# A change to a kernel

A Trainium2 kernel in raw Bass. Each change is traced through the code before it is run; then its result is given, and at the end why.

## The inputs

From the reference program:

~~~python
kernel_name = 'mk_sandwich_d1_jaxref_r4_a33b64'
~~~

The reference program's inputs, by name, type and shape:

~~~text
L0_attn_x: float32 [2, 1024, 512]
L0_attn_Wq: float32 [512, 512]
L0_attn_Wk: float32 [512, 512]
L0_attn_Wv: float32 [512, 512]
L0_attn_Wb: float32 [512, 16]
L0_attn_Wo: float32 [512, 512]
L0_attn_conv_q: float32 [4]
L0_attn_conv_k: float32 [4]
L0_attn_conv_v: float32 [4]
L0_attn_onorm_w: float32 [32]
L0_ffn_router_w: float32 [32, 512]
L0_ffn_e_bias: float32 [32]
L0_ffn_W_gate: float32 [32, 512, 256]
L0_ffn_W_up: float32 [32, 512, 256]
L0_ffn_W_down: float32 [32, 256, 512]
L0_ffn_shared_gate: float32 [512, 512]
L0_ffn_shared_up: float32 [512, 512]
L0_ffn_shared_down: float32 [512, 512]
~~~

## The kernel

This version passes the check below. Parts that the changes do not touch are left out, as marked.

~~~python
from contextlib import ExitStack
import concourse.bass as bass
from concourse import mybir
F32 = mybir.dt.float32
BF16 = mybir.dt.bfloat16
I32 = mybir.dt.int32
U32 = mybir.dt.uint32
ALU = mybir.AluOpType
ACT = mybir.ActivationFunctionType
AX_X = mybir.AxisListType.X
P = 128
B, SEQ, D = 2, 1024, 512
H, DK = 16, 32
TT = 128
STEPS = SEQ // TT
KT = D // P
CT = H * DK // P
HT = P // DK
CH = 32
HB = CH // 2
J = TT // CH
COLS = B * TT
I8 = CT * B
G = I8 * J
TAPS = 4
HALO = TAPS - 1
NE, EI = 32, 256
# ... lines 28 to 31 left out
NTOK = B * SEQ
CAP = -(-5 * NTOK // (4 * NE))
# ... lines 34 to 38 left out
PIECES = dict(X=1, H=1, O=1, G=4, P=12, W=8, E=8, F=8, V=4, Y=4)
BANKS = dict(X=2, H=2, O=2, G=4, P=6, W=2, E=2, F=2, V=1, Y=1)
FILL = ["BXRWW", "WWW", "WWW", "PP", "GPP", "GFF", "GFF", "GFF", "FFPP", "HPP", "PP", "VVVV", "YYYY", "PP", "", "EEEEOEEEE"]
FILLS = {0: ["BGGGGXPPPPPPPPPPPP"],
         STEPS: ["RWWW", "WWW", "WW", "F", "FF", "F", "F", "FF", "FH", "VV", "V", "V", "", "Y", "", "YYYOEEEE"], STEPS + 1: ["RWWWWWWWWeeeeFFFFFFFFHVVVVrYYYYEEEEEEEE"]}
# ... lines 44 to 79 left out
class Ring:
    def __init__(self, banks, filled, freed):
        self.banks, self.filled, self.freed = banks, filled, freed
    def bank(self, *job):
        return self.banks[JOBS[job] % RING]
    def wait_free(self, pe, *job):
        if JOBS[job] >= RING:
            pe.wait_ge(self.freed[JOBS[job] % RING], JOBS[job] // RING)
# ... lines 88 to 93 left out
def step_part(nc, ctx, dram, shared):
# ... lines 95 to 100 left out
    wring, ident, eps_ln, iota_e = shared["wring"], shared["ident"], shared["eps_ln"], shared["iota_e"]
    before, ones, slots_i, spare, tile_1, token = (shared[n] for n in ("before", "ones", "slots_i", "spare", "tile_1", "token"))
    route_m, pick_of, w_part = shared["route_m"], shared["pick_of"], shared["w_part"]
    ffn_w, late = shared["ffn_w"], shared["late"]
    wqkv = wring[:, :].rearrange("p (s k n) -> p s k n", s=3, k=KT)
    wb = sb("wb", [P, KT, H])
    wb_h = sb("wb_h", [P, KT, H])
    wo = sb("wo", [P, CT, D])
    wr = sb("wr", [P, KT, 4 * NE])
    sg_w, su_w, sd_w = (ffn_w[:, n * KT * FF:(n + 1) * KT * FF].rearrange("p (k n) -> p k n", k=KT) for n in range(3))
# ... lines 111 to 124 left out
    xnT = sb("xnT", [P, KT, COLS])
# ... lines 126 to 128 left out
    b16 = sb("b16", [H, COLS])
    beta = sb("beta", [P, CH])
    kqs = [sb(f"kq{n}", [P, G, 2, CH]) for n in range(2)]
    q_sq = sb("q_sq", [P, I8 * TT])
    k_tok = sb("k_tok", [P, G, DK])
    v_toks = [sb(f"v_tok{n}", [P, G, DK]) for n in range(2)]
# ... lines 135 to 137 left out
    knorm_tok = sb("knorm_tok", [P, G])
# ... lines 139 to 145 left out
    invT = sb("invT", [P, G, CH])
    grams = sb("grams", [P, 3, G, CH])
# ... lines 148 to 154 left out
    hT, sh_h = (late[:, n * KT * COLS:(n + 1) * KT * COLS].rearrange("p (k c) -> p k c", k=KT) for n in range(2))
    acc_sb = late[:, 2 * KT * COLS:2 * KT * COLS + B * D].rearrange("p (b d) -> p b d", b=B)
# ... lines 157 to 177 left out
    banks = [ctx.enter_context(nc.psum_tensor(f"bank{n}", [P, 512], F32)) for n in range(8)]
    ring = Ring(banks[:RING], [sem(f"filled{n}") for n in range(RING)], [sem(f"freed{n}") for n in range(RING)])
# ... lines 180 to 216 left out
    ds_done = sem("ds_done")
    state_ready = sem("state_ready")
# ... lines 219 to 243 left out
    def _(sp):
        sp.dma_start(x_in[:, :, :], x[:, 0:TT, :].rearrange("b p d -> p b d")).then_inc(x_loaded, 16)
        sp.dma_start(wqkv[:, 1, :, :], Wk.rearrange("(k p) n -> p k n", p=P)).then_inc(proj_in[1], 16)
        for n, w in ((1, conv_k), (0, conv_q), (2, conv_v)):
            sp.dma_start(taps[:, n, :], w.rearrange("(o n) -> o n", o=1).to_broadcast([P, TAPS])).then_inc(taps_in, 16)
        for n, w in ((0, Wq), (2, Wv)):
            sp.dma_start(wqkv[:, n, :, :], w.rearrange("(k p) n -> p k n", p=P)).then_inc(proj_in[n], 16)
# ... lines 251 to 275 left out
        sp.dma_start(h_d[NTOK:NTOK + CAP, :], acc_sb[0:CAP, 0, :]).then_inc(acc_out, 16)
        sp.dma_start(acc_d[NTOK:NTOK + CAP, :], acc_sb[0:CAP, 0, :]).then_inc(acc_out, 16)
# ... lines 278 to 286 left out
        for s in range(STEPS + 2):
# ... lines 288 to 293 left out
            if s == 2:
                for t in range(STEPS):
                    sp.dma_start(side_d[0:NTOK, :].rearrange("(b t p) d -> t p b d", p=TT, b=B)[t], acc_sb[:, :, :]).then_inc(side_zero, 16)
                sp.dma_start(side_d[NTOK:NTOK + CAP, :], acc_sb[0:CAP, 0, :]).then_inc(side_zero, 16)
            if 0 <= s - 2 < STEPS:
                rows(s - 2)
            if 0 < s - 1 < STEPS:
                load_residual(s - 1)
            if 0 <= s - 3:
                shared_out(s - 3)
        sp.wait_ge(rows_out, 32 * STEPS)
        sp.wait_ge(acc_out, 32 + 16 * (STEPS - 1))
        sp.wait_ge(side_zero, 16 * (STEPS + 1))
    @block.gpsimd
    def _(pool):
        g = nc.gpsimd
        g.memset(eps_ln[:, :], LN_EPS)
        g.memset(ident[:, :], 0.0).then_inc(first_go, 1)
        pool.wait_ge(first_go, 1)
        g.affine_select(out=ident[:, :], in_=ident[:, :], compare_op=ALU.not_equal, fill=1.0,
                        base=0, pattern=[[-1, P]], channel_multiplier=1).then_inc(first_consts, 1)
        g.memset(headsm[:, :], 0.0)
        g.memset(upto[:, :], 1.0)
        g.memset(pre[:, :, :, 0:HALO], 0.0)
        g.memset(state[0][:, :, :], 0.0)
        g.memset(eps_l2[:, :], L2_EPS)
        g.memset(eps_rms[:, :], RMS_EPS * DK * L2_EPS)
        g.iota(iota_g[:, :], pattern=[[1, NG]], base=0, channel_multiplier=0, allow_small_or_imprecise_dtypes=True)
        g.iota(iota_e[:, :], pattern=[[1, NE]], base=0, channel_multiplier=0, allow_small_or_imprecise_dtypes=True)
        g.memset(before[:, :], 1.0)
        g.memset(ones[:, :], 1.0)
        g.iota(slots_i[:, :], pattern=[[1, CAP]], base=0, channel_multiplier=0, allow_small_or_imprecise_dtypes=True)
        g.iota(spare[:, :], pattern=[[0, 1]], base=NTOK + P, channel_multiplier=1, allow_small_or_imprecise_dtypes=True)
        g.iota(tile_1[:, :], pattern=[[1, NT]], base=1, channel_multiplier=0, allow_small_or_imprecise_dtypes=True)
        g.iota(token[:, :], pattern=[[0, 1]], base=0, channel_multiplier=1, allow_small_or_imprecise_dtypes=True)
        g.memset(acc_sb[:, :, :], 0.0).then_inc(consts_go, 1)
        pool.wait_ge(consts_go, 1)
        made = [1]
        def alone(ins):
            made[0] += 1
            ins.then_inc(consts_go, 1)
            pool.wait_ge(consts_go, made[0])
        for n in range(HT):
            alone(g.memset(headsm[quad(n), quad(n)], 1.0 / DK))
            alone(g.affine_select(out=upto[quad(n), :], in_=upto[quad(n), :], compare_op=ALU.is_ge, fill=0.0,
                                  base=0, pattern=[[1, CH]], channel_multiplier=-1))
        g.affine_select(out=before[:, :], in_=before[:, :], compare_op=ALU.is_gt, fill=0.0,
                        base=0, pattern=[[1, P]], channel_multiplier=-1).then_inc(consts, 1)
        pool.wait_ge(wb_in, 16)
        for kt in range(KT):
            ins = g.tensor_copy(wb_h[:, kt, :].rearrange("p (a c) -> p a c", c=CT), wb[:, kt, :].rearrange("p (c a) -> p a c", c=CT))
        ins.then_inc(heads_ready, 1)
    @block.tensor
    def _(pe):
        te = nc.tensor
        def turn_x(s):
            pe.wait_ge(xn_ready, s + 1)
            for n in range(2):
                ring.wait_free(pe, "X", s, n)
                bank = ring.bank("X", s, n)
                for k in range(2):
                    for b in range(B):
                        kt = 2 * n + k
                        m = te.transpose(bank[:, k * COLS + b * TT:k * COLS + (b + 1) * TT], x_in[:, b, kt * P:(kt + 1) * P], ident[:, :])
                m.then_inc(ring.full("X", s, n), 1)
        def betas(s):
            pe.wait_ge(heads_ready, 1)
            pe.wait_ge(xnT_ready, 2 * (s + 1))
            if s > 1:
                pe.wait_ge(o_out, J * (s - 1))
            for kt in range(KT):
                m = te.matmul(ps_c[1][0:H, COLS:2 * COLS], wb_h[:, kt, :], xnT[:, kt, :], start=(kt == 0), stop=(kt == KT - 1))
            m.then_inc(beta_done, 1)
        def project(s, n, c):
            w, half = (1, 0, 2)[n // 2], n % 2
            if c == 0:
                pe.wait_ge(xnT_ready, 2 * (s + 1))
                pe.wait_ge(proj_in[w], 16)
                ring.wait_free(pe, "P", s, n)
            bank = ring.bank("P", s, n)
            ct = 2 * half + c
            for kt in range(KT):
                m = te.matmul(bank[:, c * COLS:(c + 1) * COLS], wqkv[:, w, kt, ct * P:(ct + 1) * P], xnT[:, kt, :],
                              start=(kt == 0), stop=(kt == KT - 1))
            if c == 1:
# ... lines 379 to 384 stand in the diff
            for i in range(I8):
                for hh in range(HT):
                    m = te.matmul(bank[quad(hh), i * 64:(i + 1) * 64], kq[quad(hh), i * J + j, 0, :], kq[quad(hh), i * J + j, :, :].rearrange("p a c -> p (a c)"),
                                  start=True, stop=True)
            m.then_inc(ring.full("G", s, j), 1)
        def core(s, fill):
            kq, gram_q = kqs[s % 2], 1 + s % 2
            for j in range(J):
# ... lines 393 to 398 stand in the diff
                    for hh in range(HT):
                        m = te.matmul(here[quad(hh), i * 64:(i + 1) * 64], now[quad(hh), i, :], kq[quad(hh), i * J + j, :, :].rearrange("p a c -> p (a c)"),
                                      start=(i == 0), stop=False, skip_group_check=True)
                m.then_inc(ks_done, 1)
                fill(4 * j)
                if j == 0:
                    pe.wait_ge(beta_ready, min(s + 2, STEPS))
                    if s >= 2:
                        pe.wait_ge(score_ready, s - 1)
# ... lines 408 to 413 stand in the diff
                        m = te.matmul(aside[quad(hh), i * DK:(i + 1) * DK], invT[quad(hh), i * J + j, :], resid[quad(hh), i, :], start=True, stop=True)
                m.then_inc(solved, 1)
                fill(4 * j + 1)
                pe.wait_ge(unew_ready, J * s + j + 1)
                if J * s + j < J * STEPS - 1:
                    for i in range(I8):
                        for hh in range(HT):
                            m = te.matmul(aside[quad(hh), i * DK:(i + 1) * DK], k_tok[quad(hh), i * J + j, :], unew[quad(hh), i, :], start=True, stop=True)
                    m.then_inc(ds_done, 1)
                fill(4 * j + 2)
                for i in range(I8):
                    for hh in range(HT):
                        m = te.matmul(here[quad(hh), i * 64 + DK:(i + 1) * 64], unew[quad(hh), i, :], grams[quad(hh), gram_q, i * J + j, :],
# ... lines 427 to 432 stand in the diff
        def output_squares(s):
            pe.wait_ge(sums_ready, s + 1)
            for half in range(2):
                ring.wait_free(pe, "O", s, half)
                bank = ring.bank("O", s, half)
                for c in range(2):
                    cols = slice((2 * half + c) * COLS, (2 * half + c + 1) * COLS)
                    m = te.matmul(bank[:, c * COLS:(c + 1) * COLS], headsm[:, :], o_r[:, cols], start=True, stop=True)
                m.then_inc(ring.full("O", s, half), 1)
        def out_proj(s, b, ct):
            if ct == 0:
                pe.wait_ge(on_ready, s + 1)
                pe.wait_ge(wo_scaled, 1)
                ring.wait_free(pe, "W", s, b)
            bank = ring.bank("W", s, b)
            m = te.matmul(bank[:, :], o_ch[:, ct * B + b, :], wo[:, ct, :], start=(ct == 0), stop=(ct == CT - 1))
            if ct == CT - 1:
                m.then_inc(ring.full("W", s, b), 1)
        def turn_h(s):
            if s == STEPS - 1:
                stay_awake(4)
            pe.wait_ge(h_ready, s + 1)
            for n in range(2):
                ring.wait_free(pe, "H", s, n)
                bank = ring.bank("H", s, n)
                for k in range(2):
                    for b in range(B):
                        kt = 2 * n + k
                        m = te.transpose(bank[:, k * COLS + b * TT:k * COLS + (b + 1) * TT], h[:, b, kt * P:(kt + 1) * P], ident[:, :])
                m.then_inc(ring.full("H", s, n), 1)
        def router(s):
            pe.wait_ge(small_in, 16 * SMALL)
            pe.wait_ge(hT_ready, 2 * (s + 1))
            pe.wait_ge(beta_ready, min(s + 4, STEPS))
            pe.wait_ge(o_out, J * min(s + 2, STEPS))
            for b in range(B):
                for kt in range(KT):
                    m = te.matmul(ps_c[1][:, b * P:(b + 1) * P], hT[:, kt, b * TT:(b + 1) * TT], wr[:, kt, :], start=(kt == 0), stop=(kt == KT - 1))
            m.then_inc(score_done, 1)
        def shared_up(s, section, a, q):
            half, w = "EF".index(section), (sg_w, su_w)[a]
            if q == 0:
                pe.wait_ge(weights_in, 16 * 4)
                pe.wait_ge(hT_ready, 2 * (s + 1))
                ring.wait_free(pe, section, s, a)
            bank = ring.bank(section, s, a)
            c = q // 2
            ft = 2 * half + c
            for kt in range(2 * (q % 2), 2 * (q % 2) + 2):
                m = te.matmul(bank[:, c * COLS:(c + 1) * COLS], w[:, kt, ft * P:(ft + 1) * P], hT[:, kt, :], start=(kt == 0), stop=(kt == KT - 1))
            if q == 3:
                m.then_inc(ring.full(section, s, a), 1)
        def shared_down(s, section, ft):
            b = "VY".index(section)
            if ft == 0:
                pe.wait_ge(hid_ready, s + 1)
                ring.wait_free(pe, section, s, 0)
            bank = ring.bank(section, s, 0)
            m = te.matmul(bank[:, :], sh_h[:, ft, b * TT:(b + 1) * TT], sd_w[:, ft, :], start=(ft == 0), stop=(ft == FT - 1))
            if ft == FT - 1:
                m.then_inc(ring.full(section, s, 0), 1)
        def fill_for(body):
            slots = pieces_of(body)
            def fill(at):
                for c, step, n in slots[at]:
                    if c == "B":
                        betas(step)
                    elif c in "Rr":
                        router(step)
                    elif c == "X":
                        turn_x(step)
                    elif c == "H":
                        turn_h(step)
                    elif c == "O":
                        output_squares(step)
                    elif c == "G":
                        gram(step, n)
                    elif c == "P":
                        project(step, n // 2, n % 2)
                    elif c == "W":
# ... lines 513 to 530 left out
    def _(act):
        sc_e = nc.scalar
        class Steps:
            count = 0
        def link(ins):
            Steps.count += 1
            ins.then_inc(act_step, 1)
            act.wait_ge(act_step, Steps.count)
        def end_steps():
            act.sem_clear(act_step)
            Steps.count = 0
# ... lines 542 to 551 left out
        def take_x(s):
            for n in range(2):
                ring.wait_full(act, "X", s, n)
                link(sc_e.activation(xnT[:, 2 * n:2 * n + 2, :], ring.bank("X", s, n)[:, :].rearrange("p (k c) -> p k c", k=2), ACT.Copy))
                release("X", s, n)
                act.sem_inc(xnT_ready, 1)
        def take_beta(s):
# ... lines 559 to 561 left out
            link(sc_e.activation(b16[:, :], ps_c[1][0:H, COLS:2 * COLS], ACT.Exp, scale=-1.0))
            link(sc_e.activation(b16[:, :], b16[:, :], ACT.Ln, bias=1.0))
            sc_e.activation(b16[:, :], b16[:, :], ACT.Exp, scale=-1.0).then_inc(beta_ready, 1)
        def take_projection(s, n):
# ... lines 566 to 574 left out
            bank = ring.bank("P", s, n)[:, :].rearrange("p (i t) -> p i t", t=TT)
            sc_e.activation(pre[:, w, 4 * half:4 * half + 4, HALO:], bank, ACT.Copy)
            link(sc_e.activation(cv[:, w, 4 * half:4 * half + 4, :], bank, ACT.Copy, scale=taps[:, w, TAPS - 1:TAPS]))
# ... lines 578 to 593 left out
        def take_new(s, j):
            act.wait_ge(solved, J * s + j + 1)
            sc_e.activation(unew[:, :, :], ps_c[(j + 1) % 2][:, 0:256].rearrange("p (i d) -> p i d", d=DK), ACT.Copy).then_inc(unew_ready, 1)
        def take_output(s, j):
            act.wait_ge(o_done, J * s + j + 1)
# ... lines 599 to 602 left out
        def output_norm(s):
            ring.wait_full(act, "O", s, 1)
            for half in range(2):
                part = o_r[:, half * 512:(half + 1) * 512]
                ring.wait_full(act, "O", s, half)
                link(sc_e.activation(part, ring.bank("O", s, half)[:, :], ACT.Ln, bias=eps_rms[:, 0:1]))
# ... lines 609 to 611 left out
        def take_h(s):
            for n in range(2):
                ring.wait_full(act, "H", s, n)
                link(sc_e.activation(hT[:, 2 * n:2 * n + 2, :], ring.bank("H", s, n)[:, :].rearrange("p (k c) -> p k c", k=2), ACT.Copy))
# ... lines 616 to 623 left out
        def scale_y(s):
# ... lines 625 to 627 left out
            for b in range(B):
                link(sc_e.activation(x2[:, b, :], ring.bank("W", s, b)[:, :], ACT.Identity, bias=shift[:, 1, b:b + 1], scale=rs[:, 1, b:b + 1]))
# ... lines 630 to 636 left out
        def gate_factor(s, half):
            section = "EF"[half]
            ring.wait_full(act, section, s, 0)
            sigmoid(sh_h[:, 2 * half:2 * half + 2, :], ring.bank(section, s, 0)[:, :].rearrange("p (f c) -> p f c", f=2)).then_inc(gate_sig, 1)
        def take_shared(s, b):
# ... lines 642 to 645 left out
            link(sc_e.activation(acc_sb[:, b, :], ring.bank("VY"[b], s, 0)[:, :], ACT.Copy))
# ... lines 647 to 754 left out
    def _(dve):
        v = nc.vector
        class Steps:
            count = 0
        def link(ins):
            Steps.count += 1
            ins.then_inc(dve_step, 1)
            dve.wait_ge(dve_step, Steps.count)
        def end_steps():
            dve.sem_clear(dve_step)
            Steps.count = 0
# ... lines 766 to 825 left out
        def masks(s, j):
            ring.wait_full(dve, "G", s, j)
            bank = ring.bank("G", s, j)[:, :].rearrange("p (i a c) -> p a i c", i=I8, a=2)
            both = grams[:, 0:2 + s % 2:1 + s % 2, :, :].rearrange("p a (i j) c -> p j a i c", j=J)[:, j]
            link(v.tensor_tensor(both, bank, upto[:, :].rearrange("p (a i c) -> p a i c", i=1, a=1).to_broadcast([P, 2, I8, CH]), ALU.mult))
            dve.sem_inc(ring.free("G", s, j), 1)
# ... lines 832 to 846 left out
        def scale_v(s):
# ... lines 848 to 850 left out
            link(v.tensor_tensor(v_tok[:, :, :], v_tok[:, :, :], knorm_tok[:, :].rearrange("p (g o) -> p g o", o=1).to_broadcast([P, G, DK]), ALU.mult))
# ... lines 852 to 874 left out
        def hidden_gate(s, half):
# ... lines 876 to 878 left out
            link(v.tensor_tensor(out, ring.bank(*gate)[:, :], out, ALU.mult))
            dve.sem_inc(ring.free(*gate), 1)
        def hidden_up(s, half):
# ... lines 882 to 884 left out
            link(v.tensor_tensor(out, ring.bank(*up)[:, :], out, ALU.mult))
# ... lines 886 to 888 left out
        def residual(s, j):
            dve.wait_ge(ks_done, J * s + j + 1)
            link(v.transpose(resid[:, :, :], ps_c[j % 2][:, :].rearrange("p (i a c) -> p i a c", a=2, c=CH)[:, :, 0, :]))
            v.tensor_tensor(resid[:, :, :], resid[:, :, :], v_toks[s % 2][:, :, :].rearrange("p (i j) d -> p j i d", j=J)[:, j], ALU.subtract).then_inc(resid_ready, 1)
        def next_state(s, j):
            now, new = state[j % 2], state[(j + 1) % 2]
            dve.wait_ge(ds_done, J * s + j + 1)
# ... lines 896 to 903 left out
        def rows_moments(s):
            for b in range(B):
                ring.wait_full(dve, "W", s, b)
            moments(1, s, [ring.bank("W", s, b)[:, :] for b in range(B)])
# ... lines 908 to 915 left out
        def one_hot(dst, index, iota, n, m, count, width):
            t = hot[:, 0:m * count * width].rearrange("p (m k e) -> p m k e", m=m, k=count)
            link(v.tensor_tensor(t, iota[:, :].rearrange("p (a b e) -> p a b e", a=1, b=1).to_broadcast([P, m, count, width]),
                                 index[:, 0:m, n, 0:count].rearrange("p m (k o) -> p m k o", o=1).to_broadcast([P, m, count, width]), ALU.is_equal))
# ... lines 920 to 986 left out
        for j in range(J):
# ... lines 988 to 1116 left out
def expert_part(nc, ctx, dram, shared):
# ... lines 1118 to 1122 left out
    wring, ident, eps, iota_e = shared["wring"], shared["ident"], shared["eps_ln"], shared["iota_e"]
    before, ones, slots_i, spare, tile_1, token = (shared[n] for n in ("before", "ones", "slots_i", "spare", "tile_1", "token"))
# ... lines 1125 to 1128 left out
    SLOTS = 8
    TURNS_E = NE // SLOTS
# ... lines 1131 to 1134 left out
    per_expert = 3 * EI * KT
# ... lines 1136 to 1139 left out
    sg_w, su_w, sd_w = (ffn_w[:, n * KT * FF:(n + 1) * KT * FF].rearrange("p (k n) -> p k n", k=KT) for n in range(3))
    hT, sh_h = (late[:, n * KT * COLS:(n + 1) * KT * COLS].rearrange("p (k c) -> p k c", k=KT) for n in range(2))
    acc_sb = late[:, 2 * KT * COLS:2 * KT * COLS + B * D].rearrange("p (b d) -> p b d", b=B)
    hid_f = sh_h[:, 2:4, :]
    w_gate = [w[:, 0:1024].rearrange("p (k i) -> p k i", k=KT) for w in slots]
    w_up = [w[:, 1024:2048].rearrange("p (k i) -> p k i", k=KT) for w in slots]
# ... lines 1146 to 1150 left out
    at_slot = sb("at_slot", [P, NT, TOPK, CAP], BF16)
# ... lines 1152 to 1154 left out
    row_i = sb("row_i", [P, NE], I32)
    slot_w = sb("slot_w", [P, NE])
    gidx = [sb(f"gidx{q}", [P, 1], I32) for q in range(XG)]
    sidx = [sb(f"sidx{q}", [P, 1], I32) for q in range(4)]
    xg = [sb(f"xg{q}", [P, D]) for q in range(4)]
    xg += [chosen[:, 4 * q:4 * q + 4, :, :].rearrange("p t k e -> p (t k e)") for q in range(4)]
    xgT = [sb(f"xgT{q}", [P, KT, P]) for q in range(2)]
    sg = [sb(f"sg{q}", [P, 2, CAP]) for q in range(2)]
    hid = [sb(f"hid{q}", [P, 2, CAP]) for q in range(2)]
# ... lines 1164 to 1188 left out
    w_in = [sem(f"w_in{q}") for q in range(SLOTS)]
# ... lines 1190 to 1199 left out
    sidx_ready = sem("sidx_ready")
# ... lines 1201 to 1203 left out
    r_in = sem("r_in")
    acc_in = [sem(f"acc_in{n}") for n in range(STEPS)]
    z_in = sem("z_in")
    z_stats = sem("z_stats")
    z_rstd = sem("z_rstd")
    z_shifts = sem("z_shifts")
    z_norm = sem("z_norm")
    z_first = sem("z_first")
    z_out = sem("z_out")
    dve_chain = sem("dve_chain")
    act_chain = sem("act_chain")
    pool_passed = sem("pool_passed")
    block = ctx.enter_context(nc.Block())
    acc_t = acc_d[0:NTOK, :].rearrange("(p t b) d -> t p b d", p=P, b=B)
    side_t = side_d[0:NTOK, :].rearrange("(p t b) d -> t p b d", p=P, b=B)
    out_t = out.rearrange("b s d -> (b s) d").rearrange("(p t b) d -> t p b d", p=P, b=B)
    tile_in = [a_in[n // ZR][:, n % ZR, :, :] for n in range(STEPS)]
    other_in = [slots[ZQ + n // ZR][:, (n % ZR) * B * D:(n % ZR + 1) * B * D].rearrange("p (b d) -> p b d", b=B) for n in range(STEPS)]
    def over_experts(eng, step, done=0):
        for q in range(done, SLOTS):
            step(q, q)
        with eng.Fori(1, TURNS_E - 1) as r:
            for q in range(SLOTS):
                step(SLOTS * r + q, q)
        for q in range(SLOTS):
            step(NE - SLOTS + q, q)
    def since(eng, semaphore, e, count, each=1):
        if not (isinstance(e, int) and count <= 0):
            eng.wait_ge(semaphore, each * count)
    def to_side(e, q):
        return q % 2 == 1
    def wait_added(eng, e, q):
        if to_side(e, q):
            eng.wait_ge(added_side, 16 * (e // 2 + 1) if isinstance(e, int) else 8 * (e - q) + 16 * (q // 2 + 1))
        else:
            eng.wait_ge(added, 16 * (e // 2 + 1) if isinstance(e, int) else 8 * (e - q) + 16 * (q // 2 + 1))
    @block.sync
    def _(sp):
        def load(e, q):
            since(sp, y_done, e, e - SLOTS + 1)
            sp.dma_start(w_gate[q], W_gate.rearrange("e (p k) i -> e p k i", k=KT)[e]).then_inc(w_in[q], 16)
            sp.dma_start(w_up[q], W_up.rearrange("e (p k) i -> e p k i", k=KT)[e]).then_inc(w_in[q], 16)
            sp.dma_start(w_down[q], W_down.rearrange("e (k p) d -> e p k d", p=P)[e]).then_inc(w_in[q], 16)
            if isinstance(e, int) and e >= NE - SLOTS:
                sp.dma_start(r_all[:, 2 * q:2 * q + 2, :], x2_d.rearrange("(p t) d -> p t d", p=P)[:, 2 * q:2 * q + 2, :]).then_inc(r_in, 16)
        for q in EARLY:
            load(q, q)
        for n in range(FIRST):
            sp.wait_ge(gathered[n], 16)
        sp.wait_ge(ffn_out, B)
        sp.dma_start(acc_d[0:NTOK, :].rearrange("(b t p) d -> t p b d", p=TT, b=B)[STEPS - 1], acc_sb[:, :, :]).then_inc(ffn_stored, 16)
        sp.wait_ge(ffn_down, B)
        load(4, 4)
        sp.wait_ge(ffn_stored, 16)
        load(3, 3)
        load(5, 5)
        over_experts(sp, load, SLOTS)
        sp.wait_ge(y_done, NE)
        wait_added(sp, NE - 2, SLOTS - 2)
        for n in range(2):
            sp.dma_start(other_in[n], acc_t[n]).then_inc(acc_in[n], 16)
        wait_added(sp, NE - 1, SLOTS - 1)
        for n in range(STEPS):
            sp.dma_start(tile_in[n], side_t[n]).then_inc(side_in[n], 16)
            if n + 2 < STEPS:
                sp.dma_start(other_in[n + 2], acc_t[n + 2]).then_inc(acc_in[n + 2], 16)
        for n in range(STEPS):
            sp.wait_ge(z_first, n + 1)
            sp.dma_start(out_t[n], tile_in[n]).then_inc(z_out, 16)
        sp.wait_ge(z_out, 16 * STEPS)
    @block.gpsimd
    def _(pool):
        g = nc.gpsimd
        for q in range(2):
            ins = g.memset(xgT[q][:, :, :], 0.0)
        ins.then_inc(padded, 1)
        def gather(e, q):
            since(pool, turned, e, e - XG + 1)
            g.tensor_copy(gidx[q % XG][0:CAP, :], row_i[0:CAP, bass.ds(e, 1)]).then_inc(gidx_ready, 1)
            pool.wait_ge(gidx_ready, e + 1)
# ... lines 1284 to 1291 stand in the diff
                pool.wait_ge(ffn_stored, 16)
            rows = side_d if to_side(e, q) else acc_d
            done = added_side if to_side(e, q) else added
            if not (isinstance(e, int) and e < 2):
                wait_added(pool, e - 2, (q - 2) % SLOTS)
            pool.sem_inc(pool_passed, 1)
            g.indirect_dma_start(out=rows[:, :], out_offset=bass.IndirectOffsetOnAxis(ap=sidx[q % 4][0:CAP, 0:1], axis=0),
                                 in_=ys[q % 4][0:CAP, :], in_offset=None, compute_op=ALU.add).then_inc(done, 16)
        AHEAD = 5
        def step(e, q):
            gather(e, q)
            if not (isinstance(e, int) and e < AHEAD):
                scatter(e - AHEAD, (q - AHEAD) % SLOTS)
        pool.wait_ge(rows_ready, 1)
        over_experts(pool, step)
        for e in range(NE - AHEAD, NE):
            scatter(e, e % SLOTS)
        for n in range(STEPS):
            pool.wait_ge(side_in[n], 16)
            pool.wait_ge(acc_in[n], 16)
            g.tensor_tensor(tile_in[n], tile_in[n], other_in[n], ALU.add).then_inc(z_in, 1)
    @block.tensor
    def _(pe):
        te = nc.tensor
        masks = route_m[:, :, :, :].rearrange("p b t e -> p (b t e)")
        te.matmul(ps_p[:, :], before[:, :], masks, start=True, stop=False, skip_group_check=True)
        for n in range(1, NT):
            m = te.matmul(ps_p[:, n * NE:], ones[:, :], masks[:, 0:(NT - n) * NE], start=False, stop=(n == NT - 1), skip_group_check=True)
        m.then_inc(counted, 1)
        def shared_up(a):
            w = (sg_w, su_w)[a]
            for c in range(2):
                for kt in range(KT):
                    m = te.matmul(ps_x[a][:, c * COLS:(c + 1) * COLS], w[:, kt, (2 + c) * P:(3 + c) * P], hT[:, kt, :], start=(kt == 0), stop=(kt == KT - 1))
            m.then_inc(ffn_up, 1)
        def shared_down(b):
            pe.wait_ge(ffn_hid, 1)
            for ft in range(FT):
                m = te.matmul(ps_y[b][:, :], sh_h[:, ft, b * TT:(b + 1) * TT], sd_w[:, ft, :], start=(ft == 0), stop=(ft == FT - 1))
            m.then_inc(ffn_down, 1)
        for a in range(2):
            shared_up(a)
        for n in range(1):
            te.matmul(ps_g[0][:, :], ident[:, :], sd_w[:, n, :], start=True, stop=True)
        pe.wait_ge(facts_ready, 1)
        pe.wait_ge(token_facts, 1)
        for t in range(NT):
            if t % QT == 0:
                pe.wait_ge(slots_ready, t // QT + 1)
            for k in range(TOPK):
                m = te.matmul(ps_t[0:CAP, 0:FACTS * NE], at_slot[:, t, k, :], fact[:, t, k, :, :].rearrange("p f e -> p (f e)"),
                              start=(t == 0 and k == 0), stop=(t == NT - 1 and k == TOPK - 1))
        m.then_inc(table_done, 1)
        for b in range(B):
            shared_down(b)
        def turn(e, q):
            x = xg[q % XG][0:CAP, :].rearrange("c (p k) -> c k p", k=KT)
            pe.wait_ge(gathered[q % XG], 16 * (e // XG + 1) if isinstance(e, int) else 2 * (e - q) + 16)
            since(pe, xgT_ready, e, e - 1)
            for k in range(KT):
                m = te.transpose(ps_x[q % 2][:, k * P:k * P + CAP], x[:, k, :], ident[0:CAP, 0:CAP])
            m.then_inc(turned, 1)
        def gate_up(e, q):
            pe.wait_ge(w_in[q], 48 * (e // SLOTS + 1) if isinstance(e, int) else 6 * (e - q) + 48)
            pe.wait_ge(xgT_ready, e + 1)
            since(pe, hid_ready, e, e - 1)
            for a, w in enumerate((w_gate[q], w_up[q])):
                for i in range(2):
                    for k in range(KT):
                        m = te.matmul(ps_g[q % 2][:, (2 * a + i) * P:(2 * a + i + 1) * P], w[:, k, i * P:(i + 1) * P], xgT[q % 2][:, k, :],
                                      start=(k == 0), stop=(k == KT - 1))
            m.then_inc(gu_done, 1)
        def down(e, q):
            pe.wait_ge(hid_ready, e + 1)
            since(pe, ys_ready, e, e - 1)
            for i in range(2):
                m = te.matmul(ps_y[q % 2][0:CAP, :], hid[q % 2][:, i, :], w_down[q][:, i, :], start=(i == 0), stop=(i == 1))
            m.then_inc(y_done, 1)
        def step(e, q):
            turn(e, q)
            if not (isinstance(e, int) and e < 2):
                down(e - 2, (q - 2) % SLOTS)
# ... lines 1374 to 1376 left out
        down(NE - 2, SLOTS - 2)
        down(NE - 1, SLOTS - 1)
    @block.scalar
    def _(act):
        sc_e = nc.scalar
        def rows(e, q):
            act.wait_ge(turned, e + 1)
            since(act, gu_done, e, e - 1)
            sc_e.activation(xgT[q % 2][:, :, 0:CAP], ps_x[q % 2][:, :].rearrange("p (k c) -> p k c", k=KT)[:, :, 0:CAP], ACT.Copy).then_inc(xgT_ready, 1)
        def gate(e, q):
            act.wait_ge(gu_done, e + 1)
            s = sg[q % 2][:, :, :]
            sc_e.activation(s, ps_g[q % 2][:, 0:2 * P].rearrange("p (i c) -> p i c", i=2)[:, :, 0:CAP], ACT.Exp, scale=-1.0).then_inc(act_chain, 1)
# ... lines 1390 to 1394 left out
        def step(e, q):
            rows(e, q)
            if not (isinstance(e, int) and e < 1):
                gate(e - 1, (q - 1) % SLOTS)
# ... lines 1399 to 1415 left out
        gate(NE - 1, SLOTS - 1)
# ... lines 1417 to 1433 left out
    def _(dve):
        v = nc.vector
        class Steps:
            count = 0
        def link(ins):
            Steps.count += 1
            ins.then_inc(dve_chain, 1)
            dve.wait_ge(dve_chain, Steps.count)
        def end_steps():
            dve.sem_clear(dve_chain)
            Steps.count = 0
# ... lines 1445 to 1453 left out
        def slots_of(n):
            part = slice(n * QT, (n + 1) * QT)
            v.tensor_tensor(at_slot[:, part, :, :], slot[:, part, :].rearrange("p t (k o) -> p t k o", o=1).to_broadcast([P, QT, TOPK, CAP]),
                            slots_i[:, :].rearrange("p (a b c) -> p a b c", a=1, b=1).to_broadcast([P, QT, TOPK, CAP]), ALU.is_equal).then_inc(slots_ready, 1)
# ... lines 1458 to 1468 left out
        link(v.tensor_copy(table[0:CAP, :, :], ps_t[0:CAP, 0:FACTS * NE].rearrange("p (f e) -> p f e", e=NE)))
        t_ = table[0:CAP, :, :]
        link(v.scalar_tensor_tensor(out=row_f[0:CAP, :], in0=t_[:, 3, :], scalar=float(P), in1=t_[:, 4, :], op0=ALU.mult, op1=ALU.add))
        link(v.tensor_scalar(tmp_f[0:CAP, :], t_[:, 3, :], 0.0, None, ALU.is_equal))
        link(v.scalar_tensor_tensor(out=row_f[0:CAP, :], in0=tmp_f[0:CAP, :], scalar=spare[0:CAP, 0:1], in1=row_f[0:CAP, :], op0=ALU.mult, op1=ALU.add))
        v.tensor_scalar(row_i[0:CAP, :], row_f[0:CAP, :], float(-P), None, ALU.add).then_inc(rows_ready, 1)
        link(v.tensor_tensor(slot_w[0:CAP, :], t_[:, 1, :], t_[:, 2, :], ALU.add))
        link(v.tensor_tensor(slot_w[0:CAP, :], slot_w[0:CAP, :], t_[:, 0, :], ALU.add))
        end_steps()
        def gate(e, q):
            dve.wait_ge(sg_ready, e + 1)
            since(dve, y_done, e, e - 1)
            gates = ps_g[q % 2][:, :].rearrange("p (a i c) -> p a i c", a=2, i=2)[:, :, :, 0:CAP]
# ... lines 1482 to 1484 left out
        def weigh(e, q):
            dve.wait_ge(y_done, e + 1)
            if not (isinstance(e, int) and e < 4):
                wait_added(dve, e - 4, (q - 4) % SLOTS)
            v.tensor_scalar(ys[q % 4][0:CAP, :], ps_y[q % 2][0:CAP, :], slot_w[0:CAP, bass.ds(e, 1)], None, ALU.mult).then_inc(ys_ready, 1)
        def step(e, q):
            if not (isinstance(e, int) and e < 1):
                gate(e - 1, (q - 1) % SLOTS)
            if not (isinstance(e, int) and e < 2):
                weigh(e - 2, (q - 2) % SLOTS)
        over_experts(dve, step)
        gate(NE - 1, SLOTS - 1)
        weigh(NE - 2, SLOTS - 2)
        weigh(NE - 1, SLOTS - 1)
# ... lines 1499 to 1510 left out
        def z_add(r, q):
            n = ZQ * r + q
            dve.wait_ge(z_norm, n + 1)
            dve.wait_ge(r_in, 16 * SLOTS)
# ... lines 1515 to 1522 left out
def delta_moe_layer(nc, x, Wq, Wk, Wv, Wb, Wo, conv_q, conv_k, conv_v, onorm_w, router_w, e_bias,
                    W_gate, W_up, W_down, s_gate, s_up, s_down, out):
    x2_d = nc.dram_tensor("x2_rows", [NTOK, D], F32, kind="Internal").ap()
    h_d = nc.dram_tensor("h_rows", [NTOK + CAP, D], F32, kind="Internal").ap()
    beta_d = nc.dram_tensor("beta_rows", [H, COLS], F32, kind="Internal").ap()
    acc_d = nc.dram_tensor("moe_rows", [NTOK + CAP, D], F32, kind="Internal").ap()
    side_d = nc.dram_tensor("side_rows", [NTOK + CAP, D], F32, kind="Internal").ap()
    with ExitStack() as both:
        def sb(name, shape, dt=F32):
            return both.enter_context(nc.sbuf_tensor(name, shape, dt))
        shared = dict(
# ... lines 1534 to 1537 left out
            ffn_w=sb("ffn_w", [P, 3 * KT * FF]),
            late=sb("late", [P, 3 * 1024]),
            ident=sb("ident", [P, P]),
            eps_ln=sb("eps_ln", [P, 1]),
            iota_e=sb("iota_e", [P, NE]),
            before=sb("before", [P, P], BF16),
            ones=sb("ones", [P, P], BF16),
            slots_i=sb("slots_i", [P, CAP]),
# ... lines 1546 to 1573 left out
~~~

## The check

Each version is built for the chip and then run in the instruction-level simulator with its race detector on. The run must end, and the outputs must be finite and agree with the reference within bounds. A version can fail by a data race, a semaphore race, a deadlock, NaN or inf, wrong values, a read of memory that it has not written, or a refusal by the build. The simulator fills memory that was never written with NaN and refuses most reads of bytes that still belong to an earlier tile. The race detector takes semaphore waits and drains, with what follows from them, as order. Queue order serves between TensorE's matmuls and transposes, except in the row-tile case below; on another engine it does not order a compute instruction's write after an earlier compute instruction's read, whatever the distance. It also counts as data races, when nothing orders them, two engines on one PSUM bank and 32-partition quadrant, reads included; two matmuls from different row tiles of one tiling mode into one bank and quadrant; and two Pool instructions in which different Q7 cores both read or both write the same 16 partitions, the cores being counted from each operand's start partition. A wait on an engine's compute instruction covers its earlier compute instructions. Most reads of SBUF or PSUM bytes last written under another tensor's name are refused, padding included.

## Change 1, to the kernel above

~~~diff
--- before.py
+++ after.py
@@ -379,6 +379,9 @@
                 m.then_inc(ring.full("P", s, n), 1)
         def gram(s, j):
             kq = kqs[s % 2]
+            if s == STEPS - 1 and j == 0:
+                ring.wait_free(pe, "G", s, j)
+                stay_awake_in(ring.bank("G", s, j), 5)
             pe.wait_ge(kq_ready, 2 * (s + 1))
             ring.wait_free(pe, "G", s, j)
             bank = ring.bank("G", s, j)
@@ -393,6 +396,8 @@
                 now, here, aside = state[j % 2], ps_c[j % 2], ps_c[(j + 1) % 2]
                 if j == 0:
                     pe.wait_ge(kq_ready, 2 * (s + 1))
+                if s == STEPS - 2 and j == J - 1:
+                    stay_awake_in(here, 10)
                 if J * s + j > 0:
                     pe.wait_ge(state_ready, J * s + j)
                 for i in range(I8):
@@ -408,6 +413,8 @@
                     pe.wait_ge(inv_ready, s + 1)
                 if J * s + j > 0:
                     pe.wait_ge(o_out, J * s + j)
+                if s == STEPS - 2 and j == 2:
+                    stay_awake_in(aside, 3)
                 pe.wait_ge(resid_ready, J * s + j + 1)
                 for i in range(I8):
                     for hh in range(HT):
@@ -427,6 +434,9 @@
                                       start=False, stop=(i == I8 - 1), skip_group_check=True)
                 m.then_inc(o_done, 1)
                 fill(4 * j + 3)
+        def stay_awake_in(bank, count):
+            for n in range(count):
+                te.matmul(bank[:, COLS:2 * COLS], ident[:, :], wqkv[:, 0, n % KT, 0:COLS], start=True, stop=True, skip_group_check=True)
         def stay_awake(count):
             for n in range(count):
                 te.matmul(ps_c[0][:, :], ident[:, :], wo[:, n % CT, :], start=True, stop=True)
@@ -1284,8 +1294,13 @@
             pool.sem_inc(pool_passed, 1)
             g.indirect_dma_start(out=xg[q % XG][0:CAP, :], out_offset=None, in_=h_d[:, :],
                                  in_offset=bass.IndirectOffsetOnAxis(ap=gidx[q % XG][0:CAP, 0:1], axis=0)).then_inc(gathered[q % XG], 16)
+        def scatter_rows(e, q):
+            g.tensor_copy(sidx[q % 4][0:CAP, :], row_i[0:CAP, bass.ds(e, 1)]).then_inc(sidx_ready, 1)
         def scatter(e, q):
-            g.tensor_copy(sidx[q % 4][0:CAP, :], row_i[0:CAP, bass.ds(e, 1)]).then_inc(sidx_ready, 1)
+            if not (isinstance(e, int) and e == NE - 1):
+                scatter_rows(e, q)
+            if isinstance(e, int) and e == NE - 2:
+                scatter_rows(NE - 1, SLOTS - 1)
             pool.wait_ge(sidx_ready, e + 1)
             pool.wait_ge(ys_ready, e + 1)
             if isinstance(e, int) and e == 0:
~~~

### Trace

1. The hunks, in order.
- `gram`: at s = 7, j = 0, an extra `ring.wait_free` and 5 filler matmuls into ring bank ("G", 7, 0).
- `core`, first: at s = 6, j = 3, 10 fillers into `here` = `ps_c[1]`, ahead of the `state_ready` wait.
- `core`, second: at s = 6, j = 2, 3 fillers into `aside` = `ps_c[1]`, between the `o_out` and `resid_ready` waits.
- `stay_awake_in`: writes `bank[:, 256:512]` (COLS = 256) on 128 partitions, reads `ident` and `wqkv[:, 0, n % 4, 0:256]`, `start=True`.
- `scatter`: the copy into `sidx` for e = 31 moves into `scatter(30)`; it touches `sidx`, `row_i` and `sidx_ready`.

2. Are the filler's operands legal? `ident` is F32 [128, 128], the moving operand is [128, 256], and the output is 256 fp32 columns inside one bank. `project` already feeds `wqkv` as the stationary operand against `xnT`, declared with the default dtype; the declaration of `wring` is left out. `wqkv[:, 0]` is loaded through `proj_in[0]`, and `project` waits with `pe.wait_ge(proj_in[w], 16)` from the first body on, so the read follows the load. Lines 251 to 293 are partly left out, so a later rewrite of `wring` in this part is not visible.

3. Filler in `gram(7, 0)`. Is the bank free? `ring.wait_free(pe, "G", s, j)` precedes the fillers and waits for the previous reader's release. The second, identical wait is met by the same count. The real matmuls cover `i * 64:(i + 1) * 64` for i = 0..7, all 512 columns on each of 4 quadrants, with `start=True`, so the filler values are overwritten. `masks` reads after `wait_full`, which covers earlier TensorE instructions.

4. Row tiles. The filler uses the whole 128-row array; the gram matmuls use 32-row tiles. The check counts two row tiles of one tiling mode, and these are two modes. The Trainium skill, "TensorE: Matmul & The Clock Gate", states that matmuls start and end in program order, so queue order covers this pair.

5. Filler at s = 6, j = 2. Here `here` = `ps_c[0]` and `aside` = `ps_c[1]`. The readers of `ps_c[1]` from j = 1, where it was `here`:
- `residual(6, 1)` on VectorE, covered by `resid_ready` ≥ 26, waited on at j = 1.
- `take_output(6, 1)` on ScalarE, covered by `pe.wait_ge(o_out, J * s + j)` = 26, which stands directly above the fillers.
- `next_state(6, 0)` read `ps_c[1]` at j = 0, covered by `state_ready` ≥ 25.
- `residual(6, 2)` runs alongside but reads `ps_c[j % 2]` = `ps_c[0]`, another bank.

6. `betas` and `router` also write `ps_c[1]`. FILL[0] is "BXRWW", so by the printed strings both run in slot 0, at j = 0. `take_beta` is covered at j = 0 by `beta_ready` ≥ min(8, 8) = 8. The reader of the router scores is left out. The solve matmuls that follow the fillers write the same bank with only the `resid_ready` wait in between, and the j = 1 matmuls write all 512 columns of it earlier still, so that reader has to be done by j = 1. Columns 256:512 hold nothing live, since the solve uses `i * DK` up to 256 and `take_new` reads `[:, 0:256]`. The hunk at j = 2 is ordered by the `o_out` wait.

7. Filler at s = 6, j = 3. Now `here` = `ps_c[3 % 2]` = `ps_c[1]`, which was `aside` at j = 2. The TensorE order at j = 2:
- Solve into `ps_c[1][:, 0:256]`, then `solved` = 27.
- `pe.wait_ge(unew_ready, 27)`, which covers ScalarE's `take_new` read.
- 26 < 31, so the `k_tok` matmuls write `aside[quad(hh), i * DK:(i + 1) * DK]` again and `m.then_inc(ds_done, 1)` brings `ds_done` to 27.
- `fill(10)`, the output matmuls into `ps_c[0]`, `o_done`, `fill(11)`.
- j = 3 opens, and the 10 fillers write `ps_c[1][:, 256:512]`.
- Only then comes `pe.wait_ge(state_ready, J * s + j)` = 27.

8. Who reads `ps_c[1]` in that window? `next_state(6, 2)` on VectorE starts with `dve.wait_ge(ds_done, J * s + j + 1)` = 27. Its read and its increment lie in lines 896 to 903, which are left out. The printed lines show that the product signalled by `ds_done` sits in `aside`, and that `next_state` is the printed waiter on that semaphore. It turns `state[j % 2]` into `state[(j + 1) % 2]`, which the j = 3 matmuls read as `now` after the `state_ready` wait. So VectorE reads `ps_c[1][:, 0:256]` on all four quadrants between `ds_done` = 27 and `state_ready` = 27.

9. Does a wait between `ds_done` = 27 and the fillers cover that read? `fill(10)` is "PP" and `fill(11)` is "VVVV".
- `project` waits on `xnT_ready` and `proj_in`, which come from ScalarE and DMA.
- `project` and `shared_down` call `ring.wait_free`, which concerns releases of ring banks by their earlier readers.
- `shared_down` waits on `hid_ready`, from `hidden_up` on VectorE. Its F pieces sit in slots 5 to 8, ahead of slot 10, where `ds_done` is raised.
- `FILLS` replaces only bodies 0, 8 and 9, and `pieces_of` is left out.

The VectorE issue order is also left out, so cover through a chain is conceivable, for one if `hidden_up` is queued after `next_state(6, 2)`. The printed line meant for this order is the `state_ready` wait, and the fillers stand above it.

10. Do disjoint columns save it? The fillers write 256:512 and the reader takes 0:256, so no byte is shared and no value changes in the simulator. The Trainium skill, "PSUM — Partial Sum Buffer", states that two engines on one bank and quadrant collide even on disjoint columns, and the check counts this as a data race. The fillers span 128 partitions, so every quadrant is hit. Without that chain, a TensorE write and a VectorE read of `ps_c[1]` are unordered.

11. Written-bits after the j = 3 fillers. They leave bits set on 256:512, but the first real matmul per quadrant has `start=(i == 0)`, which clears the whole bank on that quadrant. Later i overwrite, so accumulation is unaffected.

12. `scatter`, run by hand.
- e = 0..29: one increment each, and the wait is for e + 1.
- e = 30: copies into `sidx[6 % 4]` = `sidx[2]` (count 31) and `sidx[7 % 4]` = `sidx[3]` (count 32); the wait is for ≥ 31.
- e = 31: no copy; the wait is for 32, which is reached, so nothing hangs.

Does the early write of `sidx[3]` overtake the scatter DMA of e = 27, which reads it? `scatter(29)` runs `wait_added(pool, 27, 3)`, that is `added_side` ≥ 16 × (13 + 1) = 224, the full count of the fourteenth side scatter. That precedes `scatter(30)`. Whether the wait for 31, with two increments outstanding from one engine, draws a semaphore complaint is a lesser question. It lies in the second part and is met later.

13. Weighing. The hunks in `gram`, at j = 2 and in `scatter` each have a printed wait that orders them. The fillers at s = 6, j = 3 write bank `ps_c[1]` ahead of the `state_ready` wait, while `next_state(6, 2)` may still read that bank. This comes first in the run, and the detector judges by order rather than timing. The remaining doubt is an indirect cover through the `hid_ready` or ring waits of slots 10 and 11. The forecast is a PSUM bank conflict reported as a data race.

Verdict before the run: it fails with a data race (chance of passing: 27 in 100).

### Result

The version failed with a data race.

~~~text
PsumBankConflict: PSUM bank conflict (core 0): DVE READ(bank7) and the earlier PE WRITE(bank7) both use PSUM bank 7, partitions 0-31, and nothing orders them: the earlier instruction is PE instruction #5334 and engine DVE is only synchronized with PE instructions through #5288.
Prior Instruction I-6128 :  PE Matmult out=[dt.float32@bank7_set+256:[[512, 128], [1, 256]]] in=[dt.float32@wring_set+512:[[6144, 128], [1, 256]], dt.float32@ident_set:[[128, 128], [1, 128]]] start_tensor_calc=True stop_tensor_calc=True tile_size=(128, 128) tile_position=(0, 0) 
Current Instruction I-10240 : DVE TensorTensor wait:S[ds_done]>=27 out=[dt.float32@state1_set:[[256, 128], [1, 256]]] in=[dt.float32@state0_set:[[256, 128], [1, 256]], dt.float32@bank7_set:[[512, 128], [1, 256]]] op=AluOpType.add  update:S[state_ready]++1
~~~

## Trying a fix

Steps 7 to 10 found it: I-6128, PE #5334, is a filler in bank7, `ps_c[1]`; I-10240 is `next_state(6, 2)`, waiting for `ds_done` 27, with DVE synchronized only through #5288. The fix moves the fillers behind the `state_ready` wait; `ps_c[0]` awaits `o_out` there.

~~~diff
--- before.py
+++ after.py
@@ -397,8 +397,8 @@
                 if j == 0:
                     pe.wait_ge(kq_ready, 2 * (s + 1))
+                if J * s + j > 0:
+                    pe.wait_ge(state_ready, J * s + j)
                 if s == STEPS - 2 and j == J - 1:
                     stay_awake_in(here, 10)
-                if J * s + j > 0:
-                    pe.wait_ge(state_ready, J * s + j)
                 for i in range(I8):
                     for hh in range(HT):
~~~

The state addition that reads bank7 raises `state_ready` to 27, so the moved fillers start after that read, where the real matmuls already write the bank. No count or space changes. The early `sidx_ready` increment follows the counted one on Pool and should be safe. The main remaining risk is a rewrite of `wring` in left-out lines that is not ordered after the fillers' reads; that doubt weighs less than the direct cure. Chance of passing: 77 in 100.

The patched version passed the check.

The run confirms that ordering the 10 fillers behind `state_ready` clears the conflict, with no second fault behind it; it was not run on a chip. The patch cures the fault. It gives up the fillers' overlap with the wait for the state. A ring bank behind its `ring.wait_free`, as in the `gram` hunk, is another place that could keep that overlap. The doubt about a rewrite of `wring` was a guess at left-out lines, and the check reported none.

## Why change 1 failed

The check counts two engines on one PSUM bank and 32-partition quadrant as a data race, and the Trainium skill, "PSUM — Partial Sum Buffer", adds that they collide even on disjoint columns. Before the change, the first write into `here` at j = 3 came after the `state_ready` wait, and that protected the read. A chip would be harmed when the accesses overlap: by that page the run ends with status 1004 and the reader mostly gets wrong data, here the state.

The trace in hindsight. Steps 7, 8 and 10 decided it and hold. Step 8 inferred the read in `next_state` from left-out lines, and the message confirms it. The doubt of steps 9 and 13, an indirect cover through `hid_ready` or ring waits, is settled: none ordered the pair. Steps 2, 6 and 9 rested on left-out lines, and steps 6 and 9 took `FILL` as the schedule without `pieces_of`. The patched version keeps the `gram`, j = 2 and `scatter` hunks, so the wait for 31 questioned in step 12 draws no complaint from the check. The increment that this wait does not count follows the counted ones on the same engine, which makes it safe.

To carry over. When filler matmuls are placed above an existing semaphore wait, find the VectorE and ScalarE reads and writes of their PSUM bank and quadrants that may still be running there, and check whether that wait was the one covering them. Unused columns of the same bank and quadrant give no protection.
